# A change to a kernel

A Trainium2 kernel in raw Bass. Each change is traced through the code before it is run; then its result is given, and at the end why.

## The inputs

From the reference program:

~~~python
kernel_name = 'mk_flamingo_gated_d2_seqx_r4_698d0b'
~~~

The reference program's inputs, by name, type and shape:

~~~text
x: float32 [32, 112, 256]
ctx_768: float32 [32, 375, 192]
g_xattn: float32 [2]
g_ffn: float32 [2]
L0_xattn_Wq: float32 [256, 256]
L0_xattn_Wk: float32 [256, 192]
L0_xattn_Wv: float32 [256, 192]
L0_xattn_Wo: float32 [256, 256]
L0_xattn_bo: float32 [256]
L0_ffn_W: float32 [256, 256]
L0_ffn_b: float32 [256]
L0_ffn_lora_down: float32 [4, 100]
L0_ffn_lora_up: float32 [50, 4]
L0_ffn_down_aux: float32 [100, 256]
L0_ffn_up_aux: float32 [256, 50]
L1_xattn_Wq: float32 [256, 256]
L1_xattn_bq: float32 [256]
L1_xattn_Wk: float32 [192, 256]
L1_xattn_bk: float32 [256]
L1_xattn_Wv: float32 [192, 256]
L1_xattn_bv: float32 [256]
L1_ffn_W_qkv: float32 [256, 768]
L1_ffn_b_qkv: float32 [768]
L1_ffn_W_gate: float32 [256, 8]
L1_ffn_b_gate: float32 [8]
L1_ffn_W_experts: float32 [8, 256, 256]
L1_ffn_b_experts: float32 [8, 256]
~~~

## The kernel

This version passes the check below. Parts that the changes do not touch are left out, as marked.

~~~python
import math
from contextlib import ExitStack
import concourse.bass as bass
from concourse import mybir
F32 = mybir.dt.float32
F16 = mybir.dt.float16
U32 = mybir.dt.uint32
ALU = mybir.AluOpType
ACT = mybir.ActivationFunctionType
AX = mybir.AxisListType
P = 128
SX = 16.0
# ... lines 13 to 18 stand in the diff
PEEL = 5
class Chain:
    def __init__(self, sem, steps, by=1):
        self.sem, self.steps, self.by = sem, steps.split(), by
    def after(self, step, b):
        return b * (self.by * len(self.steps)) + self.by * (self.steps.index(step) + 1)
def past(b):
    return not (isinstance(b, int) and b < 0)
def flamingo_kernel(nc, x, ctx_T, ctx_n, consts, consts16, k_init, gates, bias_rows, w_lin, lora_downT, down_aux, lora_upT, up_auxT,
                    w_l1v, w_l1qT, w_l1kT, b_l1q, w_qk, w_vg, b_stack, w_exp, b_exp, out):
    NB, LQ, D = x.shape
    _, LKP, NKC, DN = ctx_n.shape
    LK = LKP * NKC
    KD = D // P
    H0, HD0 = 4, D // 4
# ... lines 34 to 36 left out
    with ExitStack() as ctx:
        def sb(name, shape, dt=F32):
            return ctx.enter_context(nc.sbuf_tensor(name, shape, dt))
        def pair(name, shape):
            return sb(name + "_hi", shape, F16), sb(name + "_lo", shape, F16)
        def chain(name, steps, by=1):
            return Chain(ctx.enter_context(nc.semaphore(name)), steps, by)
        def sem(name):
            return ctx.enter_context(nc.semaphore(name))
        quad = ctx.enter_context(nc.psum_tensor("quad", [P, 4, 512], F32))
        bankD, bankC, bankB, bankE = (ctx.enter_context(nc.psum_tensor(f"bank{n}", [P, 512], F32)) for n in "DCBE")
# ... lines 48 to 53 left out
        c16 = sb("c16", list(consts16.shape), F16)
        ones16 = c16[:, 0:LQ]
        sel2 = c16[:, LQ:5 * LQ].rearrange("p (i k) -> p i k", i=4)
        sel0 = c16[:, 5 * LQ:5 * LQ + 2 * LKP].rearrange("p (j k) -> p j k", j=2)
# ... lines 58 to 62 left out
        WQ, WK, WV, WO, WF = range(5)
        lin = sb("lin", [P, 5, KD, D])
        lin_hi, lin_lo = pair("linw", [P, 5, KD, D])
# ... lines 66 to 73 left out
        A_hi, A_lo = pair("A", [P, KD, DN])
        NQK, NVG = 2 * D, D + E
        wqk, wvg = sb("wqk", [P, KD, NQK]), sb("wvg", [P, KD, NVG])
        wqk_hi, wqk_lo = pair("wqks", [P, KD, NQK])
        wvg_hi, wvg_lo = pair("wvgs", [P, KD, NVG])
        NST = DN + NQK + NVG
        stack_f = sb("stack_f", [2, NST])
        stack_h = sb("stack_h", [2, NST], F16)
        stack = sb("stack", [P, NST], F16)
        b_A = stack[:, 0:DN]
        b_qk = stack[:, DN:DN + NQK]
        b_vg = stack[:, DN + NQK:NST]
        wex = sb("wex", [P, KD, E, D])
        wex_hi, wex_lo = pair("wexs", [P, KD, E, D])
        bex = sb("bex", [P, D])
# ... lines 89 to 99 stand in the diff
        x3, acc, xout = sb("x3", [LQ, D]), sb("acc", [LQ, D]), sb("xout", [LQ, D])
        ln_st = [sb(f"ln{n}_st", [LQ, 6]) for n in range(4)]
        ln_mv = [sb(f"ln{n}_mv", [LQ, 2]) for n in range(4)]
        ln_ve = [sb(f"ln{n}_ve", [LQ, 1]) for n in range(4)]
        ln_rs = [sb(f"ln{n}_rs", [LQ, 1]) for n in range(4)]
        xn = [sb(f"xn{n}", [LQ, D]) for n in range(4)]
        xT = [pair(f"xT{n}", [P, KD, LQ]) for n in range(4)]
# ... lines 107 to 112 stand in the diff
        mx1, m1h = sb("mx1", [LQ, 1]), sb("m1h", [P, LQ], F16)
        p1T = sb("p1T", [LKP, NKC, LQ])
        z = sb("z", [P, KD, LQ])
        rr1, gr1 = sb("rr1", [LQ, 1]), sb("gr1", [LQ, 1])
        q2_hi, q2_lo = pair("q2", [P, KD, 2, LQ])
        k2_hi, k2_lo = pair("k2", [P, KD, LQ])
        v2_hi, v2_lo = pair("v2", [LQ, H1, HD1 + 1])
# ... lines 120 to 122 left out
        rsg, cgS, cgb, cT = sb("rsg", [LQ, 1]), sb("cgS", [LQ, E]), sb("cgb", [LQ, P]), sb("cT", [P, LQ], F16)
        mx2, m2h = sb("mx2", [LQ, P]), sb("m2h", [P, LQ], F16)
        p2T = sb("p2T", [LQ, 4, 4, LQ])
        p2_hi, p2_lo = pair("p2", [LQ, 4, 4, P])
        rec2, o2 = sb("rec2", [LQ, H1]), sb("o2", [LQ, D])
        part = sb("part", [LQ, E, D])
        loads = [sem(n) for n in ("consts_loaded", "linear_loaded", "lora_loaded", "layer1_loaded", "ffn1_loaded",
                                  "experts_loaded")]
        prep, prep_pe, prep_act, prep_pool = sem("prep_dve"), sem("prep_pe"), sem("prep_act"), sem("prep_pool")
        ct_in, cn_in, x_in = chain("ct_in", "c", DMA), chain("cn_in", "c", DMA), chain("x_in", "x", DMA)
        copyAB = chain("copyAB", "c", DMA)
        copyBC = chain("copyBC", "c0 a_hi a_lo b m", DMA)
# ... lines 135 to 148 stand in the diff
        f0_s = chain("f0_s", "ps x2")
        qps = chain("qps", "ps first hi lo")
        sh1 = chain("sh1", "ps max")
        mt1 = chain("mt1", "ps copy")
        st1 = chain("st1", "ps exp")
        zs = chain("zs", "ps copy")
        o1_s = chain("o1_s", "ps recip gated x3")
        qk_s = chain("qk_s", "ps qhi khi qlo klo")
        vg_s = chain("vg_s", "ps v lo max negmax exp")
        gate_s = chain("gate_s", "top index indexf pick0 pick1 comb recip bias scaled")
        sh2 = chain("sh2", "ps max_a max_b")
        mt2 = chain("mt2", "ps copy")
        st2 = [chain(f"st2_{g}", ("ps hi exp lo", "hi exp lo")[g]) for g in range(2)]
        pv2 = chain("pv2", "ps recip gated norm")
        moe = [chain(f"moe{j}", "ps even odd") for j in range(NG)]
        moe_sum = [chain(f"moe_sum{j}", "even odd") for j in range(NG)]
        cT_s = chain("cT_s", "ps hi copy")
        cb_s = chain("cb_s", "ps")
        fin = chain("fin", "sum")
# ... lines 168 to 178 left out
        def _(sp):
# ... lines 180 to 185 left out
            def load_ctx_T(b):
                if past(b - 1):
                    sp.wait_ge(ctT[0].sem, ctT[0].after("lo", b - 1))
                    sp.wait_ge(ctT[1].sem, ctT[1].after("lo", b - 1))
                sp.dma_start(ctf[:], ctx_T[b]).then_inc(ct_in.sem, DMA)
            def load_ctx_n(c):
                if past(c - 1):
                    sp.wait_ge(zs.sem, zs.after("ps", c - 1))
# ... lines 194 to 202 left out
                    sp.wait_ge(st1.sem, st1.after("ps", b - 1))
# ... lines 204 to 208 left out
            def copy_A_to_B(a):
                sp.wait_ge(ctT[0].sem, ctT[0].after("lo", a))
                sp.wait_ge(ctT[1].sem, ctT[1].after("lo", a))
                if past(a - 1):
                    sp.wait_ge(copyBC.sem, copyBC.after("m", a - 1))
                sp.dma_start(kvB[:], kvA[:]).then_inc(copyAB.sem, DMA)
# ... lines 215 to 228 left out
            def body(a, b, c, d, e, more):
                A, B, C, DD, EE = (v is not None for v in (a, b, c, d, e))
                if A: load_x(a)
                if C: load_ctx_n(c)
                if A and more: load_ctx_T(a + 1)
                if B: copy_B_to_C(b)
                if A: copy_A_to_B(a)
# ... lines 236 to 245 left out
        def _(pe):
            mm = pe.matmul
            def group(o, terms):
                for n, (w, m) in enumerate(terms):
                    last = mm(o, w, m, start=(n == 0), stop=(n == len(terms) - 1))
                return last
            def three(wh, wl, mh, ml):
                return [(wh, mh), (wh, ml), (wl, mh)]
            pe.wait_ge(loads[2], 4 * DMA)
            mm(quad[0:RANK, 0, 0:D], ldT[:], dax[:], start=True, stop=True).then_inc(prep_pe, 1)
            pe.wait_ge(prep, 1)
            mm(quad[0:UDIM, 1, 0:D], luT[:], t1[:], start=True, stop=True).then_inc(prep_pe, 1)
            pe.wait_ge(prep, 2)
            for c in range(KD):
                last = mm(quad[:, 2, c * D:(c + 1) * D], t2[:, c * P:(c + 1) * P], uaT[:], start=True, stop=True)
            last.then_inc(prep_pe, 1)
            pe.wait_ge(loads[3], 4 * DMA)
            for m in range(KD):
                group((quad[:, 3, 0:DN], bankD[:, 0:DN])[m], [(l1q[:, c, m * P:(m + 1) * P], l1k[:, c, :]) for c in range(KD)])
            group(bankC[0:2, 0:DN], [(l1b[:, c, :], l1k[:, c, :]) for c in range(KD)]).then_inc(prep_pe, 1)
            pe.wait_ge(prep, PREP)
            pe.wait_ge(prep_pool, POOL_PREP)
            pe.wait_ge(loads[0], 7 * DMA)
            def kv_terms(w, cols, keys, stationary_w):
                wh, wl = lin_hi[:, w, :, cols], lin_lo[:, w, :, cols]
                xh, xl, xs = kvA[:, 0, keys], kvA[:, 1, keys], kvA[:, 2, keys]
                terms = [(wh[:, 0], xh), (wh[:, 0], xl), (wl[:, 0], xh), (wh[:, 1], xs), (wl[:, 1], xs)]
                return terms if stationary_w else [(m, w) for w, m in terms]
            def project_k(a):
                pe.wait_ge(ctT[0].sem, ctT[0].after("lo", a))
                pe.wait_ge(ctT[1].sem, ctT[1].after("lo", a))
                if past(a - 1):
                    pe.wait_ge(st0[0].sem, st0[0].after("exp", a - 1))
                for m in range(KD):
                    last = group(quad[:, m, 0:LK], kv_terms(WK, slice(m * P, (m + 1) * P), slice(0, LK), True))
                last.then_inc(kps.sem, 1)
            def project_v(a):
                if past(a - 1):
                    pe.wait_ge(st0[1].sem, st0[1].after("exp", a - 1))
                for c in range(NKC):
                    last = group(quad[0:LKP, 2 + c // 2, c % 2 * D:(c % 2 + 1) * D],
                                 kv_terms(WV, slice(0, D), slice(c * LKP, (c + 1) * LKP), False))
                last.then_inc(vps.sem, 1)
            def norm_T(n, b, bank, free, step, fb):
# ... lines 290 to 292 left out
                for c in range(KD):
                    last = pe.transpose(bank[:, c * LQ:(c + 1) * LQ], xn[n][:, c * P:(c + 1) * P], ident[0:LQ, 0:LQ])
                last.then_inc(xTs[n].sem, 1)
            def project_q(b):
                pe.wait_ge(xTs[0].sem, xTs[0].after("lo", b))
                h, l = xT[0]
                for m in range(KD):
                    cols = slice(m * P, (m + 1) * P)
                    last = group(bankB[:, m * LQ:(m + 1) * LQ], [t for c in range(KD) for t in three(
                        lin_hi[:, WQ, c, cols], lin_lo[:, WQ, c, cols], h[:, c, :], l[:, c, :])])
                last.then_inc(qs.sem, 1)
# ... lines 304 to 310 stand in the diff
                    r, c = slice(h % 2 * HD0, h % 2 * HD0 + HD0), h // 2
                    last = mm(quad[0:LQ, h, 0:LK], q_hi[r, c, :], k_hi[r, c, :], start=True, stop=True)
                    if h % 2:
                        last.then_inc(sh0[h // 2].sem, 1)
            def max0_T(b):
                pe.wait_ge(sh0[0].sem, sh0[0].after("max", b))
                pe.wait_ge(sh0[1].sem, sh0[1].after("max", b))
                pe.wait_ge(qs.sem, qs.after("lo", b))
                pe.transpose(bankB[:, 0:LQ], mx0[:], ident[0:LQ, 0:LQ]).then_inc(mt0.sem, 1)
            def scores0_T(g, b):
                pe.wait_ge(mt0.sem, mt0.after("copy", b))
                for c in ((0, 1), (2,))[g]:
                    keys = slice(c * LKP, (c + 1) * LKP)
                    for j in range(2):
                        for n in range(4):
                            for r in range(2):
                                rows = slice(64 * r, 64 * r + 64)
                                w = (k_hi[rows, j, keys], k_lo[rows, j, keys], k_hi[rows, j, keys], sel0[rows, j, :])[n]
                                m = (q_hi[rows, j, :], q_hi[rows, j, :], q_lo[rows, j, :], m0h[rows, :])[n]
                                o = (c % 2 * 2 + j) * LQ
# ... lines 331 to 341 stand in the diff
                for c in range(KD):
                    last = pe.transpose(bankB[:, c * LQ:(c + 1) * LQ], o0[:, c * P:(c + 1) * P], ident[0:LQ, 0:LQ])
                last.then_inc(ot_s.sem, 1)
            def project_o(b):
                pe.wait_ge(ot_s.sem, ot_s.after("lo", b))
                group(bankB[0:LQ, 0:D], [t for c in range(KD) for t in three(
                    oT_hi[:, c, :], oT_lo[:, c, :], lin_hi[:, WO, c, :], lin_lo[:, WO, c, :])]).then_inc(wo_s.sem, 1)
            def ffn0(c_):
                pe.wait_ge(xTs[1].sem, xTs[1].after("lo", c_))
                h, l = xT[1]
                group(bankB[0:LQ, 0:D], [t for c in range(KD) for t in three(
                    h[:, c, :], l[:, c, :], lin_hi[:, WF, c, :], lin_lo[:, WF, c, :])]).then_inc(f0_s.sem, 1)
            def query_keys(c_):
                pe.wait_ge(xTs[2].sem, xTs[2].after("lo", c_))
                h, l = xT[2]
                for m in range(KD):
                    cols = slice(m * P, (m + 1) * P)
                    last = group(bankC[:, m * LQ:(m + 1) * LQ], [t for c in range(KD) for t in three(
                        A_hi[:, c, cols], A_lo[:, c, cols], h[:, c, :], l[:, c, :])] + [(b_A[:, cols], ones16)])
                last.then_inc(qps.sem, 1)
            def scores1(c_):
                pe.wait_ge(qps.sem, qps.after("lo", c_))
                pe.wait_ge(copyBC.sem, copyBC.after("m", c_))
                group(bankC[0:LQ, 0:LK], [(qp_hi[:, 0, :], kc0[:, 0, :]), (qp_hi[:, 1, :], kcA[:])]).then_inc(sh1.sem, 1)
# ... lines 366 to 368 left out
            def scores1_T(c_):
                pe.wait_ge(mt1.sem, mt1.after("copy", c_))
                for c in range(NKC):
                    keys = slice(c * LKP, (c + 1) * LKP)
                    last = group(bankC[0:LKP, c * LQ:(c + 1) * LQ], [
                        (kc0[:, 0, keys], qp_hi[:, 0, :]), (kc0[:, 0, keys], qp_lo[:, 0, :]), (kc0[:, 1, keys], qp_hi[:, 0, :]),
                        (kcA[:, keys], qp_hi[:, 1, :]), (kcB[:, keys], qp_lo[:, 1, :]), (kcm[:, keys], m1h[:])])
                last.then_inc(st1.sem, 1)
            def sums1(c_):
                pe.wait_ge(st1.sem, st1.after("exp", c_))
                pe.wait_ge(cn_in.sem, cn_in.after("c", c_))
                for m in range(KD):
                    last = group(bankC[:, m * LQ:(m + 1) * LQ],
                                 [(ctn[:, c, m * P:(m + 1) * P], p1T[:, c, :]) for c in range(NKC)])
                last.then_inc(zs.sem, 1)
            def out1(c_):
                pe.wait_ge(zs.sem, zs.after("copy", c_))
                group(bankC[0:LQ, 0:D + 1], [(z[:, c, :], wv1[:, c, :]) for c in range(KD)]).then_inc(o1_s.sem, 1)
            def project_qk(d):
                pe.wait_ge(xTs[3].sem, xTs[3].after("lo", d))
                h, l = xT[3]
                for m in range(4):
                    cols = slice(m * P, (m + 1) * P)
                    last = group(bankD[:, m * LQ:(m + 1) * LQ], [t for c in range(KD) for t in three(
                        wqk_hi[:, c, cols], wqk_lo[:, c, cols], h[:, c, :], l[:, c, :])] + [(b_qk[:, cols], ones16)])
                last.then_inc(qk_s.sem, 1)
            def project_vg(d):
                pe.wait_ge(xTs[3].sem, xTs[3].after("lo", d))
                if past(d - 1):
                    pe.wait_ge(moe[NG - 1].sem, moe[NG - 1].after("odd", d - 1))
                h, l = xT[3]
                group(bankE[0:LQ, 0:NVG], [t for c in range(KD) for t in three(
                    h[:, c, :], l[:, c, :], wvg_hi[:, c, :], wvg_lo[:, c, :])] + [(ones16, b_vg)]).then_inc(vg_s.sem, 1)
            def scores2(d, a, b):
# ... lines 403 to 409 stand in the diff
                else:
                    pe.wait_ge(st2[1].sem, st2[1].after("exp", d - 1))
                for i in range(4):
                    for n in range(4):
                        r = slice(32 * n, 32 * n + 32)
                        last = mm(quad[0:LQ, n, i * LQ:(i + 1) * LQ], q2_hi[r, i // 2, i % 2, :], k2_hi[r, i // 2, :],
                                  start=True, stop=True)
                last.then_inc(sh2.sem, 1)
# ... lines 418 to 421 left out
            def scores2_T(d):
                pe.wait_ge(mt2.sem, mt2.after("copy", d))
                for c in range(KD):
                    for t in range(3):
                        for n in range(4):
                            r = slice(32 * n, 32 * n + 32)
                            mm(quad[0:LQ, n, c * 2 * LQ:(c + 1) * 2 * LQ], (k2_hi, k2_hi, k2_lo)[t][r, c, :],
                               (q2_hi, q2_lo, q2_hi)[t][r, c].rearrange("p s q -> p (s q)"), start=(t == 0), stop=False)
                    for i in (2 * c, 2 * c + 1):
                        for n in range(4):
                            r = slice(32 * n, 32 * n + 32)
                            last = mm(quad[0:LQ, n, i * LQ:(i + 1) * LQ], sel2[r, i, :], m2h[r, :], start=False,
                                      stop=(i % 2 == 1))
                last.then_inc(st2[0].sem, 1)
            def experts(j, d):
                if j == 0:
                    pe.wait_ge(vg_s.sem, vg_s.after("exp", d))
# ... lines 439 to 441 left out
                cols = slice(2 * j, 2 * j + 2)
                group(bankE[0:LQ, 0:2 * D], [t for c in range(KD) for t in three(
                    h[:, c, :], l[:, c, :], wex_hi[:, c, cols].rearrange("p e n -> p (e n)"),
                    wex_lo[:, c, cols].rearrange("p e n -> p (e n)"))]).then_inc(moe[j].sem, 1)
            def values2(d):
                pe.wait_ge(st2[0].sem, st2[0].after("lo", d))
                pe.wait_ge(st2[1].sem, st2[1].after("lo", d))
                pe.wait_ge(vg_s.sem, vg_s.after("lo", d))
                pe.wait_ge(mt2.sem, mt2.after("copy", d))
                for h in range(H1):
                    c, n, s = h // 8, h % 8 // 2, h % 2
                    last = group(bankD[:, h * (HD1 + 1):(h + 1) * (HD1 + 1)], three(
                        p2_hi[:, n, 2 * c + s, :], p2_lo[:, n, 2 * c + s, :], v2_hi[:, h, :], v2_lo[:, h, :]))
                last.then_inc(pv2.sem, 1)
# ... lines 456 to 459 left out
            def expert_bias(d):
                pe.wait_ge(cT_s.sem, cT_s.after("copy", d))
                mm(bankD[0:LQ, 0:D], cT[:], bex16[:], start=True, stop=True).then_inc(cb_s.sem, 1)
            def body(a, b, c, d, e):
                A, B, C, DD, EE = (v is not None for v in (a, b, c, d, e))
                if EE: values2(e)
                if B: norm_T(0, b, bankB, f0_s, "x2", b - 1)
# ... lines 467 to 479 left out
                if A: project_k(a)
# ... lines 481 to 483 left out
                if A: project_v(a)
# ... lines 485 to 494 left out
                if B: norm_T(1, b, bankB, wo_s, "x1", b)
                if B: ffn0(b)
                if DD: experts(3, d)
            iterations(pe, body)
        @block.scalar
# ... lines 500 to 505 stand in the diff
                    act.wait_ge(free.sem, free.after(fstep, fb))
# ... lines 507 to 517 stand in the diff
            def exp0(g, b):
# ... lines 519 to 528 stand in the diff
                act.wait_ge(qps.sem, qps.after("ps", c))
                if past(c - 1):
                    act.wait_ge(st1.sem, st1.after("ps", c - 1))
                act.activation(m1h[32:33, :], bankC[0:1, LQ:2 * LQ], ACT.Copy, scale=1 / SW).then_inc(qps.sem, 1)
            def max1_copy(c):
                hi(mt1, "ps", c, m1h[0:1, :], bankC[0:1, 0:LQ], 1 / SM, st1, "ps", c - 1)
            def exp1(c):
                act.wait_ge(st1.sem, st1.after("ps", c))
                if past(c - 1):
                    act.wait_ge(zs.sem, zs.after("ps", c - 1))
                act.activation(p1T[:], cols(bankC, NKC, LQ, LKP), ACT.Exp, scale=SX ** -2).then_inc(st1.sem, 1)
            def sums1_copy(c):
                hi(zs, "ps", c, z[:], cols(bankC, KD, LQ), 1.0, o1_s, "ps", c - 1)
            def qk_hi(d):
                act.wait_ge(qk_s.sem, qk_s.after("ps", d))
                if past(d - 1):
                    act.wait_ge(st2[0].sem, st2[0].after("ps", d - 1))
                for s in range(2):
                    last = act.activation(q2_hi[:, :, s, :], cols(bankD, KD, LQ), ACT.Identity, scale=parity[:, s:s + 1])
                last.then_inc(qk_s.sem, 1)
                act.activation(k2_hi[:], bankD[:, 2 * LQ:4 * LQ].rearrange("p (k w) -> p k w", k=KD), ACT.Copy,
                               scale=1 / SW).then_inc(qk_s.sem, 1)
            def v2_copy(d):
                act.wait_ge(vg_s.sem, vg_s.after("ps", d))
                if past(d - 1):
                    act.wait_ge(pv2.sem, pv2.after("ps", d - 1))
                act.activation(v2_hi[:, :, 0:HD1], bankE[0:LQ, 0:D].rearrange("p (h e) -> p h e", h=H1), ACT.Copy,
                               scale=1 / SW).then_inc(vg_s.sem, 1)
            def gate_exp(d):
# ... lines 558 to 560 left out
                act.activation(eg[:], bankE[0:LQ, D:D + E], ACT.Exp, bias=ng[:], scale=1 / (SX * SW), accum_out=sg[:])\
                    .then_inc(vg_s.sem, 1)
            def max2_copy(d):
                hi(mt2, "ps", d, m2h[:], bankD[:, 0:LQ], 1 / SM, st2[0], "ps", d - 1)
            def exp2(g, d):
                act.wait_ge(st2[0].sem, st2[0].after("ps", d))
                if past(d - 1):
                    act.wait_ge(pv2.sem, pv2.after("ps", d - 1))
                ps = quad[0:LQ, 2 * g:2 * g + 2, 0:4 * LQ].rearrange("p n (i q) -> p n i q", i=4)
                act.activation(p2_hi[:, 2 * g:2 * g + 2, :, 0:LQ], ps, ACT.Exp, scale=HD1 ** -0.5 / SX ** 2)\
                    .then_inc(st2[g].sem, 1)
                act.activation(p2T[:, 2 * g:2 * g + 2].rearrange("p n i q -> p n (i q)"),
                               quad[0:LQ, 2 * g:2 * g + 2, 0:4 * LQ], ACT.Exp, scale=HD1 ** -0.5 / SX ** 2)\
                    .then_inc(st2[g].sem, 1)
            def weigh_experts(j, d):
                act.wait_ge(moe[j].sem, moe[j].after("ps", d))
                act.wait_ge(gate_s.sem, gate_s.after("scaled", d))
                for n in range(2):
                    e = 2 * j + n
                    if past(d - 1):
                        act.wait_ge(moe_sum[j].sem, moe_sum[j].after("odd", d - 1))
                    act.activation(part[:, e, :], bankE[0:LQ, n * D:(n + 1) * D], ACT.Identity, scale=cgS[:, e:e + 1])\
                        .then_inc(moe[j].sem, 1)
            def xT_hi(n, b, bank, free, fstep):
# ... lines 585 to 590 stand in the diff
                if DD: qk_hi(d)
                if DD: v2_copy(d)
                if C: xT_hi(2, c, bankC, qps, "ps")
                if DD: gate_exp(d)
                if B: max0_copy(b)
                if C: qp_first(c)
                if C: hi(qps, "first", c, qp_hi[:], cols(bankC, KD, LQ), 1 / SW, st1, "ps", c - 1)
                if DD: weigh_experts(0, d)
                if B: exp0(0, b)
                if B: exp0(1, b)
                if C: max1_copy(c)
                if DD: weigh_experts(1, d)
                if A: keys_hi(a)
                if C: exp1(c)
                if A: values_copy(a)
# ... lines 606 to 609 left out
                if B: xT_hi(1, b, bankB, f0_s, "ps")
# ... lines 611 to 615 left out
        def _(dve):
            ts, stt, tt = dve.tensor_scalar, dve.scalar_tensor_tensor, dve.tensor_tensor
# ... lines 618 to 622 left out
            def split_w(dh, dl, src, scale=SW):
                prepared(ts(dh, src, scale, None, ALU.mult))
                prepared(stt(dl, src, scale, dh, ALU.mult, ALU.subtract))
            dve.wait_ge(prep_pe, 1)
            prepared(dve.tensor_copy(t1[:], quad[0:RANK, 0, 0:D]))
            dve.wait_ge(prep_pe, 2)
            prepared(dve.tensor_copy(t2[:], quad[0:UDIM, 1, 0:D]))
            dve.wait_ge(loads[1], DMA)
            dve.wait_ge(prep_pe, 3)
            prepared(tt(lin[:, WF], lin[:, WF], quad[:, 2, 0:2 * D].rearrange("p (k n) -> p k n", k=KD), ALU.add))
            split_w(lin_hi[:], lin_lo[:], lin[:])
            dve.wait_ge(prep_pe, 4)
            for m in range(KD):
                split_w(A_hi[:, m, :], A_lo[:, m, :], (quad[:, 3, 0:DN], bankD[:, 0:DN])[m])
            prepared(ts(stack_f[:, 0:DN], bankC[0:2, 0:DN], 1.0, None, ALU.mult))
            dve.wait_ge(loads[4], 4 * DMA)
            dve.wait_ge(loads[0], 7 * DMA)
            dve.wait_ge(prep_pool, POOL_PREP)
            prepared(ts(stack_f[:], stack_f[:], SW, None, ALU.mult))
            prepared(dve.tensor_copy(stack_h[:], stack_f[:]))
            prepared(stt(stack[0:2, :], stack_h[:], keep_hi_row, stack_f[:], ALU.mult, ALU.add))
# ... lines 644 to 646 left out
            prepared(stt(bex16[64:64 + E, :], bex[64:64 + E, :], 1.0, bex16[64:64 + E, :], ALU.mult, ALU.subtract))
# ... lines 648 to 650 left out
            for n, s in enumerate((1 / (SX * SW), 1 / (SX * SW), 1.0, 1 / (SX * SW), 1.0)):
                prepared(ts(gsc[:, n:n + 1], th[:, min(n, 3):min(n, 3) + 1], s, None, ALU.mult))
            for n in range(3):
                prepared(ts(gbrow[:, n, :], brow[:, n, :], th[:, n:n + 1], None, ALU.mult))
# ... lines 655 to 657 left out
            def lo(ch, b, dst, src, scale, dst_hi, free, fstep, fb):
                dve.wait_ge(ch.sem, ch.after("hi", b))
                if past(fb):
                    dve.wait_ge(free.sem, free.after(fstep, fb))
                stt(dst, src, scale, dst_hi, ALU.mult, ALU.subtract).then_inc(ch.sem, 1)
# ... lines 663 to 668 left out
                dve.wait_ge(ln[n].sem, ln[n].after("stats", b))
                dve.nop(nofuse=True)
                dve.bn_aggr(ln_mv[n][:], ln_st[n][:]).then_inc(ln[n].sem, 1)
            def normalise(n, src, b):
                dve.wait_ge(ln[n].sem, ln[n].after("rstd", b))
                if past(b - 1):
# ... lines 675 to 685 stand in the diff
                dve.wait_ge(sh0[g].sem, sh0[g].after("ps", b))
                if past(b - 1):
# ... lines 688 to 693 stand in the diff
                dve.reciprocal(rec0[:].rearrange("p (h o) -> p h o", o=1), pv[:, :, HD0:HD0 + 1]).then_inc(pv0.sem, 1)
                dve.wait_ge(pv0.sem, pv0.after("recip", b))
                if past(b - 1):
                    dve.wait_ge(ot_s.sem, ot_s.after("ps", b - 1))
                tt(o0[:].rearrange("p (h e) -> p h e", h=H0), pv[:, :, 0:HD0],
                   rec0[:].rearrange("p (h o) -> p h o", o=1).broadcast_to([LQ, H0, HD0]), ALU.mult).then_inc(pv0.sem, 1)
            def out0_lo(b):
                lo(ot_s, b, oT_lo[:], cols(bankB, KD, LQ), SX, oT_hi[:], wo_s, "ps", b - 1)
            def residual(ch, step, b, dst, bank, gate, base, base_s, frees):
# ... lines 703 to 707 left out
                stt(dst[:], bank[0:LQ, 0:D], gate, base[:], ALU.mult, ALU.add).then_inc(ch.sem, 1)
            def max1(c):
                dve.wait_ge(sh1.sem, sh1.after("ps", c))
                if past(c - 1):
                    dve.wait_ge(mt1.sem, mt1.after("ps", c - 1))
                dve.tensor_reduce(mx1[:], bankC[0:LQ, 0:LK], AX.X, ALU.max).then_inc(sh1.sem, 1)
            def recip1(c):
                dve.wait_ge(o1_s.sem, o1_s.after("ps", c))
                dve.reciprocal(rr1[:], bankC[0:LQ, D:D + 1]).then_inc(o1_s.sem, 1)
                dve.wait_ge(o1_s.sem, o1_s.after("recip", c))
                ts(gr1[:], rr1[:], gsc[:, 2:3], None, ALU.mult).then_inc(o1_s.sem, 1)
            def qk_lo(d):
                dve.wait_ge(qk_s.sem, qk_s.after("khi", d))
                if past(d - 1):
                    dve.wait_ge(st2[0].sem, st2[0].after("ps", d - 1))
                for s in range(2):
                    last = stt(q2_lo[:, :, s, :], cols(bankD, KD, LQ), parity[:, s:s + 1], q2_hi[:, :, s, :], ALU.mult,
                               ALU.subtract)
                last.then_inc(qk_s.sem, 1)
                stt(k2_lo[:], bankD[:, 2 * LQ:4 * LQ].rearrange("p (k w) -> p k w", k=KD), 1 / SW, k2_hi[:], ALU.mult,
                    ALU.subtract).then_inc(qk_s.sem, 1)
            def v2_lower(d):
                dve.wait_ge(vg_s.sem, vg_s.after("v", d))
                if past(d - 1):
                    dve.wait_ge(pv2.sem, pv2.after("ps", d - 1))
                stt(v2_lo[:, :, 0:HD1], bankE[0:LQ, 0:D].rearrange("p (h e) -> p h e", h=H1), 1 / SW, v2_hi[:, :, 0:HD1],
                    ALU.mult, ALU.subtract).then_inc(vg_s.sem, 1)
            def probs2_lo(g, d):
                dve.wait_ge(st2[g].sem, st2[g].after("exp", d))
                if past(d - 1):
                    dve.wait_ge(pv2.sem, pv2.after("ps", d - 1))
                tt(p2_lo[:, 2 * g:2 * g + 2, :, 0:LQ].rearrange("p n i q -> p (n i) q"),
                   p2T[:, 2 * g:2 * g + 2].rearrange("p n i q -> p (n i) q"),
                   p2_hi[:, 2 * g:2 * g + 2, :, 0:LQ].rearrange("p n i q -> p (n i) q"), ALU.subtract).then_inc(st2[g].sem, 1)
            def gate_negmax(d):
                dve.wait_ge(vg_s.sem, vg_s.after("lo", d))
# ... lines 744 to 747 left out
                if past(d - 1):
                    dve.wait_ge(vg_s.sem, vg_s.after("exp", d - 1))
                ts(ng[:], mg[:], -1 / (SX * SW), None, ALU.mult).then_inc(vg_s.sem, 1)
            def gate_max(d):
                dve.wait_ge(vg_s.sem, vg_s.after("exp", d))
# ... lines 753 to 763 left out
            def gate_pick(d):
# ... lines 765 to 767 left out
                ts(pick0[:], iota, topf[:, 0:1], top[:, 0:1], ALU.is_equal, ALU.mult).then_inc(gate_s.sem, 1)
                ts(pick1[:], iota, topf[:, 1:2], top[:, 1:2], ALU.is_equal, ALU.mult).then_inc(gate_s.sem, 1)
            def gate_combine(d):
# ... lines 771 to 773 left out
                tt(comb[:], pick0[:], pick1[:], ALU.add).then_inc(gate_s.sem, 1)
                dve.reciprocal(rsg[:], sg[:]).then_inc(gate_s.sem, 1)
            def gate_weights(d):
                dve.wait_ge(gate_s.sem, gate_s.after("recip", d))
                if past(d - 1):
                    dve.wait_ge(cT_s.sem, cT_s.after("ps", d - 1))
                ts(cgb[:].rearrange("p (t w) -> p t w", w=32)[:, 0:3, 0:E],
                   comb[:].rearrange("p (t e) -> p t e", t=1).broadcast_to([LQ, 3, E]), rsg[:], gsc[:, 4:5], ALU.mult, ALU.mult).then_inc(gate_s.sem, 1)
            def gate_scaled(d):
# ... lines 783 to 785 left out
                ts(cgS[:], cgb[:, 0:E], 1 / (SX * SW), None, ALU.mult).then_inc(gate_s.sem, 1)
            def max2(d):
                dve.wait_ge(sh2.sem, sh2.after("ps", d))
                if past(d - 1):
                    dve.wait_ge(mt2.sem, mt2.after("ps", d - 1))
                for g in range(2):
                    dve.tensor_reduce(mx2[:].rearrange("p (n w) -> p n w", n=4)[:, 2 * g:2 * g + 2, 0:4],
                                      quad[0:LQ, 2 * g:2 * g + 2, 0:4 * LQ].rearrange("p n (i k) -> p n i k", i=4),
                                      AX.X, ALU.max).then_inc(sh2.sem, 1)
            def norm2(d):
                pv = bankD[0:LQ, 0:H1 * (HD1 + 1)].rearrange("p (h e) -> p h e", h=H1)
                dve.wait_ge(pv2.sem, pv2.after("ps", d))
                dve.reciprocal(rec2[:].rearrange("p (h o) -> p h o", o=1), pv[:, :, HD1:HD1 + 1]).then_inc(pv2.sem, 1)
                dve.wait_ge(pv2.sem, pv2.after("recip", d))
                ts(rec2[:], rec2[:], gsc[:, 4:5], None, ALU.mult).then_inc(pv2.sem, 1)
# ... lines 801 to 803 left out
                tt(o2[:].rearrange("p (h e) -> p h e", h=H1), pv[:, :, 0:HD1],
                   rec2[:].rearrange("p (h o) -> p h o", o=1).broadcast_to([LQ, H1, HD1]), ALU.mult)\
                    .then_inc(pv2.sem, 1)
            def combine_copy(d):
                dve.wait_ge(cT_s.sem, cT_s.after("ps", d))
                if past(d - 1):
                    dve.wait_ge(cb_s.sem, cb_s.after("ps", d - 1))
                dve.tensor_copy(cT[:], bankD[:, 0:LQ]).then_inc(cT_s.sem, 1)
                dve.wait_ge(cT_s.sem, cT_s.after("hi", d))
                stt(cT[32:32 + E, :], bankD[32:32 + E, 0:LQ], 1.0, cT[32:32 + E, :], ALU.mult, ALU.subtract).then_inc(cT_s.sem, 1)
            def start_sum(d):
                dve.wait_ge(cb_s.sem, cb_s.after("ps", d))
# ... lines 816 to 818 left out
                tt(acc[:], bankD[0:LQ, 0:D], x3[:], ALU.add).then_inc(acc_s.sem, 1)
            def xT_lo(n, b, bank, free, fstep):
                lo(xTs[n], b, xT[n][1][:], cols(bank, KD, LQ), SX, xT[n][0][:], free, fstep, b - 1)
            def body(a, b, c, d, e):
                A, B, C, DD, EE = (v is not None for v in (a, b, c, d, e))
# ... lines 824 to 827 left out
                if B: xT_lo(0, b, bankB, qs, "ps")
                if DD: xT_lo(3, d, bankD, moe[NG - 1], "ps")
                if B: lo(qs, b, q_lo[:], cols(bankB, KD, LQ), 1 / SW, q_hi[:], st0[1], "ps", b - 1)
# ... lines 831 to 835 left out
                if A: ctxT_lo(0, a)
                if A: ctxT_lo(1, a)
# ... lines 838 to 841 left out
                if A: stats(0, xin, x_in, "x", a)
                if DD: gate_pick(d)
                if C: lo(qps, c, qp_lo[:], cols(bankC, KD, LQ), 1 / SW, qp_hi[:], st1, "ps", c - 1)
                if DD: gate_combine(d)
                if DD: gate_weights(d)
                if DD: gate_scaled(d)
                if C: max1(c)
# ... lines 849 to 855 stand in the diff
                if C: recip1(c)
                if C: residual(o1_s, "x3", c, x3, bankC, gr1[:, 0:1], x2g, x2g_s, [(ln[3], "xn"), (acc_s, "sum")])
                if C: stats(3, x3, o1_s, "x3", c)
                if C: mean_var(3, c)
                if B: residual(wo_s, "x1", b, x1, bankB, gsc[:, 0:1], xg, xg_s, [(ln[1], "xn"), (x1g_s, "sum")])
                if B: stats(1, x1, wo_s, "x1", b)
                if B: mean_var(1, b)
                if B: normalise(1, x1, b)
                if B: xT_lo(1, b, bankB, f0_s, "ps")
                if B: residual(f0_s, "x2", b, x2, bankB, gsc[:, 1:2], x1g, x1g_s, [(ln[2], "xn"), (x2g_s, "sum")])
                if B: stats(2, x2, f0_s, "x2", b)
                if B: mean_var(2, b)
                if DD: probs2_lo(0, d)
                if DD: probs2_lo(1, d)
            iterations(dve, body)
        @block.gpsimd
# ... lines 872 to 886 stand in the diff
                pool.wait_ge(ln[n].sem, ln[n].after("mean_var", b))
                pool.nop(nofuse=True)
                pool.tensor_scalar(ln_ve[n][:], ln_mv[n][:, 1:2], EPS, None, ALU.add).then_inc(ln[n].sem, 1)
                pool.wait_ge(ln[n].sem, ln[n].after("var_eps", b))
                pool.tensor_tensor(ln_rs[n][:], ln_ve[n][:], minus_half, ALU.pow).then_inc(ln[n].sem, 1)
            def add_bias(dst, src, n, ch, b, ready, step, free, fstep):
                pool.wait_ge(ready.sem, ready.after(step, b))
# ... lines 894 to 906 stand in the diff
                for n, step in enumerate(("even", "odd")):
                    if n:
                        pool.wait_ge(moe_sum[j].sem, moe_sum[j].after("even", d))
                    pool.wait_ge(moe[j].sem, moe[j].after(step, d))
                    pool.tensor_tensor(acc[:], part[:, 2 * j + n, :], acc[:], ALU.add).then_inc(moe_sum[j].sem, 1)
            def finish(d):
                pool.wait_ge(pv2.sem, pv2.after("norm", d))
                pool.wait_ge(moe_sum[NG - 1].sem, moe_sum[NG - 1].after("odd", d))
                if past(d - 1):
                    pool.wait_ge(stored.sem, stored.after("c", d - 1))
                pool.tensor_tensor(xout[:], o2[:], acc[:], ALU.add).then_inc(fin.sem, 1)
            def body(a, b, c, d, e):
                A, B, C, DD, EE = (v is not None for v in (a, b, c, d, e))
# ... lines 920 to 927 stand in the diff
                if DD: add_experts(2, d)
                if C: rstd(3, c)
                if B: rstd(1, b)
                if B: add_bias(x1g, x1, 1, x1g_s, b, wo_s, "x1", f0_s, "x2")
                if B: rstd(2, b)
# ... lines 933 to 939 stand in the diff
           L1_xattn_Wk, L1_xattn_bk, L1_xattn_Wv, L1_xattn_bv, L1_ffn_W_qkv, L1_ffn_b_qkv, L1_ffn_W_gate,
           L1_ffn_b_gate, L1_ffn_W_experts, L1_ffn_b_experts):
    import numpy as np
    import concourse.bacc as bacc
    from concourse.bass_utils import run_bass_kernel_spmd
    f = lambda a: np.ascontiguousarray(np.asarray(a))
    B, LQ, D = x.shape
    LK, DK = ctx_768.shape[1:]
    T = 128
# ... lines 949 to 953 left out
    ctx_T = np.concatenate([ctx, ctx[:, :, T:DK]], axis=2).transpose(0, 2, 1).reshape(B, 2, T, LK).transpose(0, 2, 1, 3)
    ctx_n = np.zeros((B, LK, 2 * T), np.float32)
    ctx_n[:, :, :DK] = ctx
    ctx_n[:, :, DK] = 1.0
    ctx_n = ctx_n.reshape(B, 3, LK // 3, 2 * T).transpose(0, 2, 1, 3)
# ... lines 959 to 966 left out
    LKP = LK // 3
    ones16 = np.zeros((T, LQ), np.float16)
    ones16[0:2] = 16.0
    sel2 = np.zeros((T, 4, LQ), np.float16)
    sel0 = np.zeros((T, 2, LKP), np.float16)
    for i in range(4):
        sel2[i::32, i] = -1024.0
# ... lines 974 to 979 stand in the diff
    k_init[0, 2] = -1024.0
    a = {k: np.asarray(v) for k, v in dict(
        wq=L0_xattn_Wq, wk=L0_xattn_Wk, wv=L0_xattn_Wv, wo=L0_xattn_Wo, wf=L0_ffn_W, l1v=L1_xattn_Wv, l1q=L1_xattn_Wq,
        l1k=L1_xattn_Wk, wqkv=L1_ffn_W_qkv, bqkv=L1_ffn_b_qkv, wg=L1_ffn_W_gate, bg=L1_ffn_b_gate).items()}
    l1kT = np.zeros((D, 2 * T), np.float32)
# ... lines 985 to 1019 left out
~~~

## The check

Each version is built for the chip and then run in the instruction-level simulator with its race detector on. The run must end, and the outputs must be finite and agree with the reference within bounds. A version can fail by a data race, a semaphore race, a deadlock, NaN or inf, wrong values, a read of memory that it has not written, or a refusal by the build. The simulator fills memory that was never written with NaN and refuses most reads of bytes that still belong to an earlier tile.

## Change 1, to the kernel above

~~~diff
--- before.py
+++ after.py
@@ -13,6 +13,7 @@
 SW = 256.0
 SM = 1024.0
 STAGES = 5
+SHIFT0 = math.log(16) * 8 * SX ** 2
 SHIFT2 = math.log(16) * 4 * SX ** 2
 EPS = 1e-5
 DMA = 16
@@ -89,11 +90,12 @@
         bex16 = sb("bex16", [P, D], F16)
         ctf = sb("ctf", [P, KD, LK])
         kvA, kvB = sb("kvA", [P, 3, LK], F16), sb("kvB", [P, 3, LK], F16)
+        kvs = sb("kvs", [P, LK], F16)
         kc0 = sb("kc0", [P, 2, LK], F16)
         kcA, kcB, kcm = (sb(n, [P, LK], F16) for n in ("kcA", "kcB", "kcm"))
         ctn = sb("ctn", [LKP, NKC, DN])
         k_hi, k_lo = pair("k", [P, KD, LK])
-        v0 = sb("v0", [LKP, NKC, H0, HD0 + 1])
+        v0_hi, v0_lo = pair("v0", [LKP, NKC, H0, HD0 + 1])
         xin, xg = sb("xin", [LQ, D]), sb("xg", [LQ, D])
         x1, x1g = sb("x1", [LQ, D]), sb("x1g", [LQ, D])
         x2, x2g = sb("x2", [LQ, D]), sb("x2g", [LQ, D])
@@ -107,6 +109,7 @@
         q_hi, q_lo = pair("q", [P, KD, LQ])
         mx0, m0h = sb("mx0", [LQ, P]), sb("m0h", [P, LQ], F16)
         p0T = sb("p0T", [LKP, 2, NKC, 2, LQ])
+        p0_hi, p0_lo = pair("p0", [LKP, 2, NKC, 2, P])
         rec0, o0 = sb("rec0", [LQ, H0]), sb("o0", [LQ, D])
         oT_hi, oT_lo = pair("oT", [P, KD, LQ])
         qp_hi, qp_lo = pair("qp", [P, KD, LQ])
@@ -135,14 +138,14 @@
         stored = chain("stored", "c", DMA)
         ctT = [chain(f"ctT{n}", "hi lo") for n in range(2)]
         kps = chain("kps", "ps hi lo")
-        vps = chain("vps", "ps copy")
+        vps = chain("vps", "ps hi lo")
         ln = [chain(f"ln{n}", "stats mean_var var_eps rstd xn") for n in range(4)]
         xTs = [chain(f"xT{n}s", "ps hi lo") for n in range(4)]
         xg_s, x1g_s, x2g_s, acc_s = (chain(n, "sum") for n in ("xg_s", "x1g_s", "x2g_s", "acc_s"))
         qs = chain("qs", "ps hi lo")
         sh0 = [chain(f"sh0_{g}", "ps max") for g in range(2)]
         mt0 = chain("mt0", "ps copy")
-        st0 = [chain(f"st0_{g}", "ps exp") for g in range(2)]
+        st0 = [chain(f"st0_{g}", "ps hi exp lo") for g in range(2)]
         pv0 = chain("pv0", "ps recip norm")
         ot_s = chain("ot_s", "ps hi lo")
         wo_s = chain("wo_s", "ps x1")
@@ -304,7 +307,7 @@
             def scores0(b):
                 pe.wait_ge(qs.sem, qs.after("hi", b))
                 pe.wait_ge(kps.sem, kps.after("lo", b))
-                pe.wait_ge(vps.sem, vps.after("copy", b))
+                pe.wait_ge(vps.sem, vps.after("lo", b))
                 if past(b - 3):
                     pe.wait_ge(st2[1].sem, st2[1].after("exp", b - 3))
                 for h in range(H0):
@@ -331,11 +334,11 @@
                                 last = mm(quad[0:LKP, 2 * g + r, o:o + LQ], w, m, start=(n == 0), stop=(n == 3))
                 last.then_inc(st0[g].sem, 1)
             def values0(b):
-                pe.wait_ge(st0[0].sem, st0[0].after("exp", b))
-                pe.wait_ge(st0[1].sem, st0[1].after("exp", b))
+                pe.wait_ge(st0[0].sem, st0[0].after("lo", b))
+                pe.wait_ge(st0[1].sem, st0[1].after("lo", b))
                 for h in range(H0):
-                    last = group(bankB[0:LQ, h * (HD0 + 1):(h + 1) * (HD0 + 1)],
-                                 [(p0T[:, h % 2, c, h // 2, :], v0[:, c, h, :]) for c in range(NKC)])
+                    last = group(bankB[:, h * (HD0 + 1):(h + 1) * (HD0 + 1)], [t for c in range(NKC) for t in three(
+                        p0_hi[:, h % 2, c, h // 2, :], p0_lo[:, h % 2, c, h // 2, :], v0_hi[:, c, h, :], v0_lo[:, c, h, :])])
                 last.then_inc(pv0.sem, 1)
             def out0_T(b):
                 pe.wait_ge(pv0.sem, pv0.after("norm", b))
@@ -403,7 +406,7 @@
                 pe.wait_ge(qk_s.sem, qk_s.after("khi", d))
                 if a is not None:
                     pe.wait_ge(kps.sem, kps.after("lo", a))
-                    pe.wait_ge(vps.sem, vps.after("copy", a))
+                    pe.wait_ge(vps.sem, vps.after("lo", a))
                 elif b is not None:
                     pe.wait_ge(st0[0].sem, st0[0].after("exp", b))
                     pe.wait_ge(st0[1].sem, st0[1].after("exp", b))
@@ -500,6 +503,7 @@
         def _(act):
             act.wait_ge(loads[0], 7 * DMA)
             act.activation(th[:], gate_in[:], ACT.Tanh).then_inc(prep_act, 1)
+            act.wait_ge(prep_pool, POOL_PREP)
             def hi(ch, step, b, dst, src, scale, free, fstep, fb):
                 act.wait_ge(ch.sem, ch.after(step, b))
                 if past(fb):
@@ -507,11 +511,16 @@
                 act.activation(dst, src, ACT.Copy, scale=scale).then_inc(ch.sem, 1)
             def cols(bank, k, w, rows=P):
                 return bank[0:rows, 0:k * w].rearrange("p (k w) -> p k w", k=k)
+            def ctxT_hi(a):
+                act.wait_ge(ct_in.sem, ct_in.after("c", a))
+                if past(a - 1):
+                    act.wait_ge(ctT[1].sem, ctT[1].after("lo", a - 1))
+                act.activation(kvs[64:P, :], ctf[64:P, 1, :], ACT.Copy, scale=SX).then_inc(ctT[1].sem, 1)
             def keys_hi(a):
                 hi(kps, "ps", a, k_hi[:], quad[:, 0:2, 0:LK], 1 / SW, st0[1], "ps", a - 1)
             def values_copy(a):
-                hi(vps, "ps", a, v0[:].rearrange("p c h e -> p (c h) e")[:, :, 0:HD0],
-                   quad[0:LKP, 2:4, :].rearrange("p n (w e) -> p (n w) e", e=HD0)[:, 0:NKC * H0, :], 1 / (SX * SW), pv0, "ps",
+                hi(vps, "ps", a, v0_hi[:].rearrange("p c h e -> p (c h) e")[:, :, 0:HD0],
+                   quad[0:LKP, 2:4, :].rearrange("p n (w e) -> p (n w) e", e=HD0)[:, 0:NKC * H0, :], 1 / SW, pv0, "ps",
                    a - 1)
             def max0_copy(b):
                 hi(mt0, "ps", b, m0h[:], bankB[:, 0:LQ], 1 / SM, st0[1], "ps", b - 1)
@@ -519,10 +528,14 @@
                 act.wait_ge(st0[g].sem, st0[g].after("ps", b))
                 if past(b - 1):
                     act.wait_ge(pv0.sem, pv0.after("ps", b - 1))
+                    act.wait_ge(st0[g].sem, st0[g].after("lo", b - 1))
                 cs = (slice(0, 2), slice(2, 3))[g]
-                w = (4, 2)[g] * LQ
-                act.activation(p0T[:, :, cs].rearrange("p r c j q -> p r (c j q)"), quad[0:LKP, 2 * g:2 * g + 2, 0:w],
-                               ACT.Exp, scale=HD0 ** -0.5 / SX ** 2).then_inc(st0[g].sem, 1)
+                ps = quad[0:LKP, 2 * g:2 * g + 2, 0:(4, 2)[g] * LQ]
+                act.activation(p0_hi[:, :, cs, :, 0:LQ].rearrange("p r c j q -> p r (c j) q"),
+                               ps.rearrange("p r (x q) -> p r x q", q=LQ), ACT.Exp, scale=HD0 ** -0.5 / SX ** 2)\
+                    .then_inc(st0[g].sem, 1)
+                act.activation(p0T[:, :, cs].rearrange("p r c j q -> p r (c j q)"), ps, ACT.Exp, scale=HD0 ** -0.5 / SX ** 2)\
+                    .then_inc(st0[g].sem, 1)
             def out0_hi(b):
                 hi(ot_s, "ps", b, oT_hi[:], cols(bankB, KD, LQ), SX, wo_s, "ps", b - 1)
             def qp_first(c):
@@ -585,6 +598,7 @@
                 hi(xTs[n], "ps", b, xT[n][0][:], cols(bank, KD, LQ), SX, free, fstep, b - 1)
             def body(a, b, c, d, e):
                 A, B, C, DD, EE = (v is not None for v in (a, b, c, d, e))
+                if A: ctxT_hi(a)
                 if B: xT_hi(0, b, bankB, qs, "ps")
                 if DD: xT_hi(3, d, bankD, moe[NG - 1], "ps")
                 if B: hi(qs, "ps", b, q_hi[:], cols(bankB, KD, LQ), 1 / SW, st0[1], "ps", b - 1)
@@ -675,11 +689,10 @@
                     dve.wait_ge(xTs[n].sem, xTs[n].after("ps", b - 1))
                 ts(xn[n][:], src[:], ln_mv[n][:, 0:1], ln_rs[n][:], ALU.subtract, ALU.mult).then_inc(ln[n].sem, 1)
             def ctxT_lo(n, a):
-                r = (slice(0, P), slice(64, P))[n]
                 dve.wait_ge(ct_in.sem, ct_in.after("c", a))
                 if past(a - 1):
                     dve.wait_ge(copyAB.sem, copyAB.after("c", a - 1))
-                lo(ctT[n], a, kvA[r, 1 + n, :], ctf[r, n, :], SX, kvA[r, 2 * n, :], vps, "ps", a - 1)
+                lo(ctT[n], a, kvA[:, 1 + n, :], ctf[:, n, :], SX, (kvA[:, 0, :], kvs[:])[n], vps, "ps", a - 1)
             def keys_lo(a):
                 lo(kps, a, k_lo[:], quad[:, 0:2, 0:LK], 1 / SW, k_hi[:], st0[1], "ps", a - 1)
             def max0(g, b):
@@ -688,6 +701,18 @@
                     dve.wait_ge(mt0.sem, mt0.after("ps", b - 1))
                 dve.tensor_reduce(mx0[:].rearrange("p (r j) -> p r j", r=2)[:, :, g], quad[0:LQ, 2 * g:2 * g + 2, 0:LK],
                                   AX.X, ALU.max).then_inc(sh0[g].sem, 1)
+            def values_lo(a):
+                lo(vps, a, v0_lo[:].rearrange("p c h e -> p (c h) e")[:, :, 0:HD0],
+                   quad[0:LKP, 2:4, :].rearrange("p n (w e) -> p (n w) e", e=HD0)[:, 0:NKC * H0, :], 1 / SW,
+                   v0_hi[:].rearrange("p c h e -> p (c h) e")[:, :, 0:HD0], pv0, "ps", a - 1)
+            def probs0_lo(g, b):
+                dve.wait_ge(st0[g].sem, st0[g].after("exp", b))
+                if past(b - 1):
+                    dve.wait_ge(pv0.sem, pv0.after("ps", b - 1))
+                cs = (slice(0, 2), slice(2, 3))[g]
+                tt(p0_lo[:, :, cs, :, 0:LQ].rearrange("p r c j q -> p r (c j) q"),
+                   p0T[:, :, cs].rearrange("p r c j q -> p r (c j) q"),
+                   p0_hi[:, :, cs, :, 0:LQ].rearrange("p r c j q -> p r (c j) q"), ALU.subtract).then_inc(st0[g].sem, 1)
             def norm0(b):
                 pv = bankB[0:LQ, 0:H0 * (HD0 + 1)].rearrange("p (h e) -> p h e", h=H0)
                 dve.wait_ge(pv0.sem, pv0.after("ps", b))
@@ -849,7 +874,10 @@
                 if DD: combine_copy(d)
                 if DD: start_sum(d)
                 if A: mean_var(0, a)
+                if B: probs0_lo(0, b)
+                if B: probs0_lo(1, b)
                 if A: keys_lo(a)
+                if A: values_lo(a)
                 if B: norm0(b)
                 if B: out0_lo(b)
                 if DD: max2(d)
@@ -872,15 +900,21 @@
         def _(pool):
             pool.memset(stack[:], 0.0).then_inc(prep_pool, 1)
             pool.memset(mx0[:], 0.0).then_inc(prep_pool, 1)
+            pool.memset(kvs[:], 0.0).then_inc(prep_pool, 1)
             pool.memset(mx2[:], 0.0).then_inc(prep_pool, 1)
             pool.memset(m1h[:], 0.0).then_inc(prep_pool, 1)
             pool.memset(cgb[:], 0.0).then_inc(prep_pool, 1)
-            pool.memset(v0[:, :, :, HD0:HD0 + 1], 1.0).then_inc(prep_pool, 1)
+            pool.memset(v0_hi[:, :, :, HD0:HD0 + 1], SX).then_inc(prep_pool, 1)
+            pool.memset(v0_lo[:, :, :, HD0:HD0 + 1], 0.0).then_inc(prep_pool, 1)
+            pool.memset(p0_hi[:], 0.0).then_inc(prep_pool, 1)
+            pool.memset(p0_lo[:], 0.0).then_inc(prep_pool, 1)
+            pool.wait_ge(prep_pool, 2)
+            pool.memset(mx0[:].rearrange("p (r j) -> p r j", r=2)[:, :, 2:3], -SHIFT0).then_inc(prep_pool, 1)
             pool.memset(v2_hi[:, :, HD1:HD1 + 1], SX).then_inc(prep_pool, 1)
             pool.memset(v2_lo[:, :, HD1:HD1 + 1], 0.0).then_inc(prep_pool, 1)
             pool.memset(p2_hi[:], 0.0).then_inc(prep_pool, 1)
             pool.memset(p2_lo[:], 0.0).then_inc(prep_pool, 1)
-            pool.wait_ge(prep_pool, 3)
+            pool.wait_ge(prep_pool, 4)
             pool.memset(mx2[:].rearrange("p (n w) -> p n w", n=4)[:, :, 4:5], -SHIFT2).then_inc(prep_pool, 1)
             pool.wait_ge(prep, PREP)
             def rstd(n, b):
@@ -894,13 +928,13 @@
                 if past(b - 1):
                     pool.wait_ge(free.sem, free.after(fstep, b - 1))
                 pool.tensor_tensor(dst[:], src[:], gbrow[:, n, :], ALU.add).then_inc(ch.sem, 1)
-            def ctxT_hi(n, a):
+            def ctxT_hi(a):
                 pool.wait_ge(ct_in.sem, ct_in.after("c", a))
                 if past(a - 1):
                     pool.wait_ge(copyAB.sem, copyAB.after("c", a - 1))
                     pool.wait_ge(vps.sem, vps.after("ps", a - 1))
                 pool.nop(nofuse=True)
-                pool.tensor_scalar(kvA[:, 2 * n, :], ctf[:, n, :], SX, 0.0, ALU.mult, ALU.add).then_inc(ctT[n].sem, 1)
+                pool.tensor_scalar(kvA[:, 0, :], ctf[:, 0, :], SX, 0.0, ALU.mult, ALU.add).then_inc(ctT[0].sem, 1)
             def add_experts(j, d):
                 before = acc_s if j == 0 else moe_sum[j - 1]
                 pool.wait_ge(before.sem, before.after("sum" if j == 0 else "odd", d))
@@ -920,8 +954,7 @@
                 if EE: finish(e)
                 if B: add_bias(xg, xin, 0, xg_s, b, x_in, "x", wo_s, "x1")
                 if C: add_bias(x2g, x2, 2, x2g_s, c, f0_s, "x2", o1_s, "x3")
-                if A: ctxT_hi(0, a)
-                if A: ctxT_hi(1, a)
+                if A: ctxT_hi(a)
                 if A: rstd(0, a)
                 if DD: add_experts(0, d)
                 if DD: add_experts(1, d)
@@ -933,7 +966,7 @@
                 if DD: add_experts(3, d)
             iterations(pool, body)
 PREP = 29
-POOL_PREP = 11
+POOL_PREP = 16
 _OUT = ((32, 112, 256), "float32")
 def kernel(x, ctx_768, g_xattn, g_ffn, L0_xattn_Wq, L0_xattn_Wk, L0_xattn_Wv, L0_xattn_Wo, L0_xattn_bo, L0_ffn_W,
            L0_ffn_b, L0_ffn_lora_down, L0_ffn_lora_up, L0_ffn_down_aux, L0_ffn_up_aux, L1_xattn_Wq, L1_xattn_bq,
@@ -974,6 +1007,7 @@
     sel2[4::32] = -1024.0
     for j in range(2):
         sel0[j::64, j] = -1024.0
+    sel0[2::64] = -1024.0
     consts16 = np.concatenate([ones16, sel2.reshape(T, -1), sel0.reshape(T, -1)], axis=1)
     k_init = np.zeros((T, 3, LK), np.float16)
     k_init[T - 1, 0:2] = 16.0
~~~

### Trace

1. Inventory in diff order.
- `SHIFT0` is a new constant.
- New SBUF tensors: `kvs` [P, LK] F16 and `p0_hi`/`p0_lo` [LKP, 2, NKC, 2, P] F16. `v0` F32 becomes the `v0_hi`/`v0_lo` F16 pair.
- `vps` becomes "ps hi lo" and `st0` becomes "ps hi exp lo".
- PE: `scores0` and `scores2` wait for vps "lo". `values0` waits for st0 "lo", multiplies the pairs, and writes all partitions of `bankB`.
- ACT: a new `prep_pool` wait, `ctxT_hi` on `kvs[64:P]`, a `v0_hi` copy, and two exps per group.
- DVE: `ctxT_lo` writes full rows. `values_lo` and `probs0_lo` are new.
- Pool: five more memsets, waits 2 and 4, and a single `ctxT_hi`.
- Constants: `POOL_PREP` is 16, and `sel0[2::64] = -1024`.

2. Pool counts. The order is stack 1, mx0 2, kvs 3, mx2 4, m1h 5, cgb 6, v0_hi 7, v0_lo 8, p0_hi 9, p0_lo 10, mx0 shift 11, v2_hi 12, v2_lo 13, p2_hi 14, p2_lo 15, mx2 shift 16. This equals `POOL_PREP = 16`. Does `wait_ge(prep_pool, 2)` cover the mx0 clear? mx0 is increment 2, all increments come from Pool, and that queue is strict FIFO. Both memsets also give each core the same partitions. `wait_ge(prep_pool, 4)` matches mx2.

3. First readers of the memset bytes. ACT writes `p0_hi`, `v0_hi` and `kvs` after its new `act.wait_ge(prep_pool, POOL_PREP)`. DVE and PE hold the same wait in their prologues. Could ACT's wait close a cycle? Pool reaches 16 before its `wait_ge(prep, PREP)`, and `th` with its `prep_act` increment is issued before ACT's wait. There is no cycle.

4. Context split. Host code stacks channels 128..191 twice, so `ctf[:,1]` holds the same 64 channels in both halves. Formerly `kvA[:,2]` had hi in rows 0-63 and lo in rows 64-127. Now the DVE result is `ctf*SX - kvs`. Rows 0-63 subtract zero and round to F16, which gives hi. Rows 64-127 subtract the F16 hi, which gives lo. The values are the same. Both SBUF inputs start at partition 0, so the quadrant hazard does not arise.

5. Ordering around `kvs`. For a=0, ACT waits for `ct_in`, writes, and ctT[1]=1. DVE waits for "hi"=1, writes, and ctT[1]=2. For a=1, ACT waits for 2 before overwriting, then sets 3. For a=31, ACT waits for 62. Every value has one producer. The overwrite of `kvA[:,2]` waits for copyAB(a-1) and vps "ps"(a-1), and project_v follows project_k on PE. `load_ctx_T` waits for both "lo" values, so ACT's read of `ctf` is covered through hi→lo. `ctxT_hi` at the head of ACT's body needs `ct_in(a)`, which SP issues after DVE's lo(a-1) in the earlier body, so nothing depends on ACT in the present one.

6. Value projection. quad holds SX·SW·v. With scale 1/SW, `v0_hi` is SX·v and the denominator column is `SX` in hi and 0 in lo, so the factor cancels in `norm0`. The source has 16 blocks of 64 over banks 2-3. The first 12 are used, matching project_v's `2 + c // 2, c % 2 * D`. `values_lo` uses the same view, with one PSUM input and one SBUF input.

7. Does anyone overwrite quad banks 2-3 before `values_lo` reads them? The next writers are scores2(d) and scores0(b). Both now wait for `vps.after("lo", ...)`, value 3a+3. In a body without `a` but with `b` there is no fresh v, and scores2 waits for st0 "exp". `keys_lo` on banks 0-1 may run beside `values_copy` on banks 2-3, which are different banks. `values_lo` follows "hi" on the same banks.

8. st0 arithmetic. For b=0: ps 1, hi 2, exp 3, lo 4. For b=1: 5 to 8. For b=31: 125 to 128. Can ps(b+1) satisfy a wait meant for lo(b)? PE issues ps(b+1) only after values0(b) has waited for 4b+4, so no. ACT also waits for lo(b-1) explicitly. project_k and project_v wait for 4(a-1)+3, the second exp, so both PSUM reads are finished by then. Names rather than literals carry the numbers, so old "ps" and "exp" waits move along.

9. Probability buffers. The `p0_hi` view has shape p, 2, (c j), LQ. For g=0 that is 2·2=4 blocks, for g=1 it is 1·2=2, and `ps` has 4 or 2 blocks of LQ. LQ is 112, so four blocks take 448 columns and fit a bank. The c stride is 2P and the j stride is P, so (c j) merges. The score offset `(c % 2 * 2 + j) * LQ` agrees. DVE reads after "exp"; the earlier hi activation is in the same FIFO and ends first. Overwriting `p0_hi` waits for pv0 "ps" and st0 "lo". Overwriting `p0_lo` waits for pv0 "ps". `p0T` is protected by "lo".

10. `values0` output. The stationary operand has 128 columns, of which 112-127 are zero from the memsets and are never rewritten. The moving operand has 65 columns, and four heads take 260 columns of bankB. Each head's group closes before the next starts, so clearing bits harms nothing. Rows 112-127 are newly written. Earlier bankB readers include qs hi/lo and the mt0 copy: max0_T waited for qs "lo", and scores0_T waited for mt0 "copy". v0_lo(b) is visible because scores0(b) waited for vps "lo" on the same PE queue.

11. Shift. `max0` fills columns 64r+g, and the constant sits at 64r+2. After the transpose and 1/1024, row 64r+2 holds about -5.545. Times -1024 this is +5678, and the exp scale 1/(8·256) makes it ln 16. Every probability is scaled by 16, finite in F16, and cancels. `sel0[2::64]` sets rows 2 and 66 for both j, and both lie within `rows`.

12. Deadlock. DVE runs combine_copy(d), start_sum(d), mean_var, probs0_lo(b), keys_lo(a), values_lo(a), norm0(b). `values_lo` needs values_copy(a), which needs pv0 ps(b), hence values0(b), hence both `probs0_lo`. These precede it on DVE. The passing scores2 waited for vps "copy"(a), which also needed values0(b), so values0 precedes scores2 on PE. The remaining question is whether values0(b), now dependent on `probs0_lo`, stands on PE before expert_bias(d), which start_sum(d) needs. PE body lines 481-483 and 485-494 are left out. The printed lines show no such inversion, and the point stays open.

13. Space. `v0` keeps its bytes. `p0` adds 6144 bytes per partition and `kvs` at most 768. The listed large tensors leave ample room. Every matmul operand in `values0` is F16, and Pool touches no PSUM.

14. Weighing. The counts, layouts, scales and overwrites close. The riskiest new access is DVE's late read of quad banks 2-3, closed by `pe.wait_ge(vps.sem, vps.after("lo", a))` and its twin in scores0. A residual risk is a cycle through the unseen PE order between values0 and expert_bias. The forecast is a pass.

Verdict before the run: it passes the check (chance of passing: 83 in 100).

### Result

The version passed the check.

## Why change 1 passed

A near version deadlocked:

~~~text
DeadlockException: Deadlock detected!
simulate(): machine quiescent with 41 timeline(s) still parked — deadlock:
  core 0 I-104: parked on SemWait { wait: SyncWait { sync_type: semaphore, id: 117, ant_name: Some("ctT1"), wait_mode: sem_ge_imm, wait_value: Some(6), wait_reg: None }, receive_overhead_ns: 0 }
  core 0 I-2911: parked on SemWait { wait: SyncWait { sync_type: semaphore, id: 142, ant_name: Some("qps"), wait_mode: sem_ge_imm, wait_value: Some(1), wait_reg: None }, receive_overhead_ns: 8 }
  core 0 I-3708: parked on SemWait { wait: SyncWait { sync_type: semaphore, id: 117, ant_name: Some("ctT1"), wait_mode: sem_ge_imm, wait_value: Some(5), wait_reg: None }, receive_overhead_ns: 11 }
[cut]
~~~

From that version to this one:

~~~diff
--- before.py
+++ after.py
@@ -599,4 +599,5 @@
             def body(a, b, c, d, e):
                 A, B, C, DD, EE = (v is not None for v in (a, b, c, d, e))
+                if A: ctxT_hi(a)
                 if B: xT_hi(0, b, bankB, qs, "ps")
                 if DD: xT_hi(3, d, bankD, moe[NG - 1], "ps")
@@ -608,5 +609,4 @@
                 if B: max0_copy(b)
                 if C: qp_first(c)
-                if A: ctxT_hi(a)
                 if C: hi(qps, "first", c, qp_hi[:], cols(bankC, KD, LQ), 1 / SW, st1, "ps", c - 1)
                 if DD: weigh_experts(0, d)
~~~

The fragile place is the position of `ctxT_hi(a)` in ACT's in-order queue. The change moves the second context copy from Pool to ACT, and DVE's `ctxT_lo(1, a)` now waits for it through `ctT[1]`.

In the passing body, `if A: ctxT_hi(a)` comes first. It waits only for `ct_in` of block a and for `ctT[1]` "lo" of a-1. SP issued that load in the previous body, so no work of the present body lies behind these waits.

In the near version the copy stood behind `qp_first(c)`. That call waits for `qps` "ps", which at c=0 is 1, as in I-2911. With c=0, a is 2: "hi" is 2·2+1 = 5, the wait of I-3708 (likely DVE's `lo`), and "lo" is 6, the wait of I-104. ACT therefore stood at `qp_first(0)` with the copy for a=2 unissued behind it, and DVE could not go on.

The return edge is that `query_keys(0)` did not run. Either `xT_lo` for stage 2 sits behind `ctxT_lo` on DVE, or the call sits behind `project_k` on PE; those body lines are left out, so which one is only likely. The deciding rule, that ACT's queue is strict FIFO, is on the skill pages; the parked waits come from the message.

On a chip. No chip run of this version is shown, and a pass in the simulator leaves that open.

The trace in hindsight. The forecast was right. Step 5 decided it: `ctxT_hi` at the head of ACT's body needs only `ct_in` of block a and the previous "lo", which the near run confirms as the point that matters. Step 14 nevertheless named the late read of quad banks 2-3 as the riskiest access; the near run broke elsewhere. The recounts hold: 16 Pool increments, 62 for a=31, 125 to 128 for b=31, 260 columns, 6144 bytes, 5678. Step 12 rested on left-out PE lines for `values0` before `expert_bias`, and step 8 on unseen PE body order; the pass settles the doubt of step 12 for the simulator.

To carry over. When a producer moves to another in-order engine, check every wait issued ahead of it in that engine's body: none may need work that itself waits for the moved producer, with the count taken at the first body where all stages involved are active.
